# A change to a kernel

A Trainium2 kernel in raw Bass. Each change is traced through the code before it is run; then its result is given, and at the end why.

## The inputs

From the reference program:

~~~python
kernel_name = 'mk_adaln_attn_ffn_d2_seqx_r4_6bc801'
~~~

The reference program's inputs, by name, type and shape:

~~~text
x: float32 [2, 1024, 256]
itok_B_0_6: int32 [2]
itok_B_0_7: int32 [2]
itok_Sx32_0_1023: int32 [1024, 32]
condB_uprev: float32 [2]
itok_B_0_8: int32 [2]
mask_SxS_bk0: bool [1024, 1024]
mask_Sx32_bk1: bool [1024, 32]
L0_cond_down_w: float32 [8, 256, 128]
L0_cond_down_b: float32 [8, 128]
L0_cond_up_w: float32 [8, 128, 256]
L0_cond_up_b: float32 [8, 256]
L0_cond_ln_g: float32 [8, 256]
L0_cond_ln_b: float32 [8, 256]
L0_attn_key: float32 [4, 256, 256]
L0_attn_value: float32 [4, 256, 256]
L0_attn_time_maa_x: float32 [256]
L0_attn_time_maa_w: float32 [256]
L0_attn_time_maa_k: float32 [256]
L0_attn_time_maa_v: float32 [256]
L0_attn_time_maa_r: float32 [256]
L0_attn_time_maa_w1: float32 [256, 128]
L0_attn_time_maa_w2: float32 [4, 32, 256]
L0_attn_time_decay: float32 [256]
L0_attn_time_decay_w1: float32 [256, 64]
L0_attn_time_decay_w2: float32 [64, 256]
L0_attn_time_faaaa: float32 [4, 64]
L0_attn_W_r: float32 [256, 256]
L0_attn_W_k: float32 [256, 256]
L0_attn_W_v: float32 [256, 256]
L0_attn_W_o: float32 [256, 256]
L0_attn_ln_w: float32 [256]
L0_attn_ln_b: float32 [256]
L0_cond2_W1: float32 [256, 1024]
L0_cond2_b1: float32 [1024]
L0_cond2_W2: float32 [1024, 192]
L0_cond2_b2: float32 [192]
L0_cond2_We: float32 [8, 1024, 64]
L0_cond2_be: float32 [8, 64]
L0_ffn_Wg: float32 [256, 8]
L0_ffn_W1: float32 [8, 256, 1024]
L0_ffn_b1: float32 [8, 1024]
L0_ffn_W2: float32 [8, 1024, 256]
L0_ffn_b2: float32 [8, 256]
L1_cond_Wq: float32 [256, 256]
L1_cond_bq: float32 [256]
L1_cond_Wk: float32 [256, 256]
L1_cond_bk: float32 [256]
L1_cond_Wv: float32 [256, 256]
L1_cond_bv: float32 [256]
L1_cond_Wo: float32 [256, 256]
L1_cond_bo: float32 [256]
L1_attn_Wq: float32 [256, 16, 64]
L1_attn_Wk: float32 [256, 16, 64]
L1_attn_Wv: float32 [256, 16, 64]
L1_attn_Wo: float32 [16, 64, 256]
L1_cond2_W1: float32 [10, 256, 64]
L1_cond2_b1: float32 [10, 64]
L1_cond2_W2: float32 [10, 64, 256]
L1_cond2_b2: float32 [10, 256]
L1_cond2_gamma: float32 [10, 256]
L1_cond2_beta: float32 [10, 256]
L1_ffn_W_r: float32 [256, 256]
L1_ffn_W_k: float32 [256, 256]
L1_ffn_W_v: float32 [256, 256]
L1_ffn_mu_r: float32 [256]
L1_ffn_mu_k: float32 [256]
~~~

## The kernel

This version passes the check below. Parts that the changes do not touch are left out, as marked.

~~~python
from contextlib import ExitStack
import numpy as np
import concourse.bass as bass
from concourse import mybir
F32 = mybir.dt.float32
BF16 = mybir.dt.bfloat16
I32 = mybir.dt.int32
U32 = mybir.dt.uint32
U8 = mybir.dt.uint8
ALU = mybir.AluOpType
ACT = mybir.ActivationFunctionType
AX = mybir.AxisListType
P = 128
B = 2
S = 1024
D = 256
N = B * S
NT = N // P
TB_ = S // P
E = 8
FH = 1024
CAP = 512
ENG = ("pe", "act", "dve", "pool", "sp")
class Prog:
    def __init__(self, nc, ctx):
        self.nc, self.ctx = nc, ctx
        self.q = {e: [] for e in ENG}
        self.n = {}
        self.seen = {e: {} for e in ENG}
        self.sem = {}
        self.k = 0
        self.bar = []
        self.phase("p0")
    def new_sem(self, name):
        self.k += 1
        s = self.ctx.enter_context(self.nc.semaphore(f"{name}_{self.k}"))
        self.n[s] = 0
        return s
    def phase(self, name):
        for e in ("pe", "act", "dve", "pool"):
            self.sem[e] = self.new_sem(f"{name}_{e}")
    def wait(self, e, *hs):
        for h in hs:
            if h is None:
                continue
            if isinstance(h, list):
                self.wait(e, *h)
                continue
            s, v = h
            if self.seen[e].get(s, 0) < v:
                self.seen[e][s] = v
                self.q[e].append(lambda eng, s=s, v=v: eng.wait_ge(s, v))
    def op(self, e, fn, *waits, inc=True):
        self.wait(e, *waits)
        if not inc:
            self.q[e].append(lambda eng: fn(eng))
            return None
        s = self.sem[e]
        self.n[s] += 1
        self.q[e].append(lambda eng, s=s: fn(eng).then_inc(s, 1))
        return (s, self.n[s])
    def dma(self, e, sem, fn, *waits):
        self.wait(e, *waits)
        self.n[sem] += 16
        self.q[e].append(lambda eng, s=sem: fn(eng).then_inc(s, 16))
        return (sem, self.n[sem])
    def barrier(self, name):
        last = [(self.sem[e], self.n[self.sem[e]]) for e in ("pe", "act", "dve", "pool")]
        last = [h for h in last if h[1]]
        self.bar = last
        for e in ("pe", "act", "dve", "pool"):
            self.wait(e, *last)
        self.phase(name)
        return last
class Arena:
    def __init__(self, t, size):
        self.t, self.size, self.lo, self.hi = t, size, 0, size
    def up(self, n, dt=F32):
        a, self.lo = self.lo, self.lo + n
        assert self.lo <= self.hi, (self.lo, self.hi)
        v = self.t[:, a:a + n]
        return v if dt == F32 else v.bitcast(dt)
    def down(self, n):
        self.hi -= n
        assert self.lo <= self.hi, (self.lo, self.hi)
        return self.t[:, self.hi:self.hi + n]
CV = ["maa_x", "maa_w", "maa_k", "maa_v", "maa_r", "decay", "faaaa", "ln_w", "ln_b", "bq", "bk", "mu_r", "mu_k", "bo"]
CIDX = {n: 2 * i for i, n in enumerate(CV)}
CB1 = 2 * len(CV)
NCV = CB1 + 8 + 64
def build(nc, a, out, dbg=None):
    with ExitStack() as ctx:
        pr = Prog(nc, ctx)
        op, dma = pr.op, pr.dma
        WORDS = 52600
        arena = Arena(ctx.enter_context(nc.sbuf_tensor("arena", [P, WORDS], F32)), WORDS)
        PS = ctx.enter_context(nc.psum_tensor("PS", [P, 8, 512], F32))
        bank_free = [[] for _ in range(8)]
        bank_at = [0]
        def bank():
            i = bank_at[0]
            bank_at[0] = (i + 1) % 8
            return i, bank_free[i]
        def mm(out_, lhsT, rhs, start, stop, waits=(), inc=None):
            return op("pe", lambda e: e.matmul(out_, lhsT, rhs, start=start, stop=stop), *waits,
                      inc=stop if inc is None else inc)
        ident = arena.up(P)
# ... lines 108 to 111 left out
        X = arena.up(NT * D).rearrange("p (t c) -> p t c", t=NT)
# ... lines 113 to 117 left out
        def cv(name, c):
            i = CIDX[name] + c
            return cvec[:, i:i + 1]
# ... lines 121 to 127 left out
        def load_id(i, n):
            def f(e):
                regs[i] = e.value_load(ids[0:1, i:i + 1], min_val=0, max_val=n - 1)
            pr.wait("sp", h_ids)
            pr.q["sp"].append(f)
        def load(sem, dst, src, *waits):
            return dma("sp", sem, lambda e: e.dma_start(dst, src), *waits)
        def load_by(sem, dst, src_of, i, *waits):
            return dma("sp", sem, lambda e: e.dma_start(dst, src_of(regs[i])), *waits)
        def kmaj(name, c=2):
            return a[name].rearrange("(c p) n -> p c n", c=c)
        base0 = arena.lo
        Xg = nc.dram_tensor("xg", (2 * E * CAP, D), F32, kind="Internal").ap()
        Ye = nc.dram_tensor("ye", (E * CAP, D), F32, kind="Internal").ap()
        s_x = pr.new_sem("s_x")
        def adapter(tag, bi, K, n_ids, idx0, down, down_b, up, up_b, gb, srcT, dstT, waits, wb):
            sem = pr.new_sem("s_ad")
            wd, wu, small, bub, zT, xb, y, st = wb
            load_id(idx0 + bi, n_ids)
            load_by(sem, wd, lambda r: a[down].rearrange("e (c p) k -> e p c k", c=2)[bass.ds(r, 1)].rearrange("e p c k -> (e p) c k"), idx0 + bi, *waits)
            load_by(sem, wu[0:K], lambda r: a[up][bass.ds(r, 1)].rearrange("e k h -> (e k) h"), idx0 + bi)
            load_by(sem, small, lambda r: a[gb][bass.ds(r, 1)].rearrange("e p c -> (e p) c"), idx0 + bi)
            h_w = load_by(sem, bub, lambda r: a[up_b][bass.ds(r, 1)].rearrange("e h -> (e h)").partition_broadcast(P), idx0 + bi)
            xs = X[:, TB_ * bi:TB_ * bi + TB_, :]
            h_xb = op("pool", lambda e: e.tensor_tensor(xb, xs, bub.unsqueeze(1).broadcast_to([P, TB_, D]), ALU.add), h_w, *waits)
            hz = []
            for n in range(2):
# ... lines 155 to 189 left out
        def adapter_space(K):
            return (arena.up(2 * K).rearrange("p (c k) -> p c k", c=2), arena.up(D), arena.up(8)[:, 0:5], arena.up(D),
                    arena.up(S), arena.up(TB_ * D).rearrange("p (t c) -> p t c", t=TB_),
                    arena.up(TB_ * D).rearrange("p (t c) -> p t c", t=TB_), arena.up(96))
        def to_T(src, dst, waits, eng="act"):
            last = []
            for g in range(2):
                for c in range(2):
                    i, fr = bank()
                    for j in range(4):
                        t = 4 * g + j
                        h = op("pe", lambda e, i=i, j=j, t=t, c=c: e.transpose(PS[:, i, P * j:P * j + P], src[:, t, P * c:P * c + P], ident), fr, waits, inc=(j == 3))
                    if eng == "act":
                        h = op("act", lambda e, i=i, c=c, g=g: e.copy(dst[:, c, 512 * g:512 * g + 512], PS[:, i, :]), h)
# ... lines 204 to 208 left out
        def finish():
            last = [(pr.sem[e], pr.n[pr.sem[e]]) for e in ("pe", "act", "dve", "pool") if pr.n[pr.sem[e]]] or pr.bar
            s_o = pr.new_sem("s_o")
            for b in range(B):
                h = dma("sp", s_o, lambda e, b=b: e.dma_start(out.rearrange("(t p) c -> p t c", p=P)[:, TB_ * b:TB_ * b + TB_, :], X[:, TB_ * b:TB_ * b + TB_, :]), last)
            pr.wait("sp", h)
            with nc.Block() as block:
                for name, eng in (("sync", "sp"), ("tensor", "pe"), ("scalar", "act"), ("vector", "dve"), ("gpsimd", "pool")):
                    def run(e, items=pr.q[eng]):
                        for it in items:
                            it(e)
                    {"sync": block.sync, "tensor": block.tensor, "scalar": block.scalar, "vector": block.vector, "gpsimd": block.gpsimd}[name](run)
# ... lines 221 to 258 left out
        arena.lo = mark2
        def full():
            return arena.up(2 * S).rearrange("p (c s) -> p c s", c=2)
# ... lines 262 to 269 left out
        KR, RR = full(), full()
        rp = full()
        Wb = arena.up(P)
        PB = arena.up(P)
        TD = arena.up(16).rearrange("p (c n) -> p c n", c=2)
        KD = [arena.up(S) for _ in range(2)]
        AT = arena.up(16 * P).rearrange("p (n h t) -> p n h t", n=8, h=2)
        KE = mT
# ... lines 278 to 283 left out
        for b in range(B):
# ... lines 285 to 383 left out
            for dl in range(16):
                L = 16 - dl
# ... lines 386 to 504 left out
        bar = pr.barrier("c")
        if dbg == "x0":
            return finish()
        arena.lo = base0
        CN = arena.up(4 * S).bitcast(BF16).rearrange("p (t k) -> p t k", t=TB_)
        PM = arena.up(2 * S).bitcast(U8).rearrange("p (t k) -> p t k", t=TB_)
# ... lines 511 to 516 left out
        NEX = 2
# ... lines 518 to 520 left out
        def get_w(e_, waits=()):
            load(s_ex[e_ % NEX], exw[e_ % NEX][0], a["L0_ffn_W1"][e_].rearrange("(c p) n -> p c n", c=2), *waits)
            h_ex[e_] = load(s_ex[e_ % NEX], exw[e_ % NEX][1], a["L0_ffn_W2"][e_].rearrange("(f p) n -> p f n", f=8))
# ... lines 524 to 539 left out
        h2 = op("pool", lambda e: e.tensor_copy(pkmf, pkm), h_pk)
# ... lines 541 to 543 left out
        def count(eng, t, j, h):
            col = pkf[:, t, j:j + 1]
            if j == 0:
                return op(eng, lambda e: e.tensor_scalar(CN[:, t, :], iota, col, None, ALU.is_equal), h_pkf)
            if eng == "dve":
                return op(eng, lambda e: e.scalar_tensor_tensor(out=CN[:, t, :], in0=iota, scalar=col, in1=CN[:, t, :], op0=ALU.is_equal, op1=ALU.add), h)
            h = op(eng, lambda e: e.tensor_scalar(hit, iota, col, None, ALU.is_equal), h)
            return op(eng, lambda e: e.tensor_tensor(CN[:, t, :], CN[:, t, :], hit, ALU.add), h)
        cn_h = [None] * TB_
        cn_work = {"pool": [(t, j) for t in range(2) for j in range(32)], "dve": [(t, j) for t in range(2, 8) for j in range(32)]}
        def pump(eng, n):
            for _ in range(min(n, len(cn_work[eng]))):
                t, j = cn_work[eng].pop(0)
                cn_h[t] = count(eng, t, j, cn_h[t])
# ... lines 558 to 563 left out
        hb = [arena.up(8 * 512).rearrange("p (f s) -> p f s", f=8) for _ in range(2)]
        hb_rd = [[], []]
        xT_h = [to_T(X[:, TB_ * b:TB_ * b + TB_, :], xT1[b], [], "dve") for b in range(B)]
        def mlp_hidden(src, s0, w, bias, func, dst, waits):
            last = None
            for f in range(8):
                i, fr = bank()
                for k in range(2):
                    h = mm(PS[:, i, :], w[:, k, P * f:P * f + P], src[:, k, s0:s0 + 512], k == 0, k == 1, [fr, waits])
                last = op("act", lambda e, i=i, f=f: e.activation(dst[:, f, :], PS[:, i, :], func, bias=cvec[:, bias + f:bias + f + 1]), h)
                bank_free[i] = [last]
            return last
        def mlp_out(src, w, bias, dst, waits, dwaits):
            hs_ = []
            for t in range(0, 4, 2):
                i, fr = bank()
                for j in range(2):
                    for f in range(8):
                        h = mm(PS[:, i, D * j:D * j + D], src[:, f, P * (t + j):P * (t + j) + P], w[:, f, :], f == 0, f == 7, [fr, waits])
                h2 = op("dve", lambda e, i=i, t=t: e.tensor_tensor(dst[:, t:t + 2, :], PS[:, i, :].rearrange("p (a c) -> p a c", a=2), bias.unsqueeze(1).broadcast_to([P, 2, D]), ALU.add), h, dwaits)
                bank_free[i] = [h2]
                hs_.append(h2)
            return h, hs_
# ... lines 587 to 603 left out
        def ra(n):
            at[0] += n
            return rt[:, at[0] - n:at[0]]
        def v8(z):
            return z.rearrange("p (t e) -> p t e", e=8)
        PR, M8, OH, PQ = ra(128), ra(128), ra(256), ra(256)
        IX = ra(128).bitcast(U32)
        IXF = ra(32).rearrange("p (k t) -> p k t", k=2)
        BS = ra(256)
        s1, s2, wk, posk, keep, sl, tk = (ra(32).rearrange("p (k t) -> p k t", k=2) for _ in range(7))
        cnt = ra(8)
        WK = ra(32).rearrange("p (k t) -> p k t", k=2)
        SI = ra(32).bitcast(I32).rearrange("p (k t) -> p k t", k=2)
        GI = ra(32).bitcast(I32).rearrange("p (k t) -> p k t", k=2)
# ... lines 618 to 621 left out
        LG = v8(PS[:, i, 0:128])
        def dv(fn, *w):
            return op("dve", fn, *w)
        mx = s1.rearrange("p k t -> p (k t)")[:, 0:16]
        sm = s2.rearrange("p k t -> p (k t)")[:, 0:16]
# ... lines 627 to 651 left out
        TOT = PS[:, i, 256:512].rearrange("p (k t e) -> p k t e", k=2, t=16)
# ... lines 653 to 658 left out
        h2 = dv(lambda e, i=i: e.tensor_tensor(PQ, PS[:, i, 0:256], BS, ALU.add), h0_)
        bank_free[i] = [h2]
        h2 = dv(lambda e: e.tensor_tensor(PQv[:, 1], PQv[:, 1], cnt.unsqueeze(1).broadcast_to([P, 16, 8]), ALU.add), h2, h1)
        h2 = dv(lambda e: e.tensor_tensor(PQ, PQ, OH, ALU.mult), h2)
        h2 = dv(lambda e: e.tensor_reduce(posk, PQv, AX.X, ALU.add), h2)
        h3 = dv(lambda e: e.tensor_scalar(keep, posk, float(CAP), None, ALU.is_lt), h2)
# ... lines 665 to 689 left out
        def get_x(e_):
            h_xg[e_] = load(s_xg[e_ % 2], xg[e_ % 2], Xg[CAP * e_:CAP * e_ + CAP, :].rearrange("(t p) c -> p t c", p=P), h_sc, xg_rd[e_ % 2])
# ... lines 692 to 694 left out
        for e_ in range(E + 1):
            pump("dve", 10)
            if e_ < E:
                u = e_ % 2
                T_ = []
# ... lines 700 to 736 left out
        def phase_e():
            arena.lo = e_mark
            arena.hi = hi0
            FP = [nc.dram_tensor(f"parts{k}", (3, D, S), BF16, kind="Internal").ap() for k in range(4)]
            Wq4, Wk4, Wv4, Wo4 = (arena.up(2 * D).rearrange("p (c n) -> p c n", c=2) for _ in range(4))
            bvb = arena.up(D)
            xT4 = arena.up(2 * S).rearrange("p (c s) -> p c s", c=2)
            K6 = [arena.up(8 * S).bitcast(BF16).rearrange("p (h s) -> p h s", h=16) for _ in range(2)]
            Q6 = [arena.up(8 * P).bitcast(BF16).rearrange("p (h s) -> p h s", h=16) for _ in range(2)]
# ... lines 746 to 766 left out
            SP_, LD_ = ub[:, 4:6], ub[:, 6:8]
            h_one = [op("pool", lambda e, v=v: e.memset(v[:, :, :, 16:17], 1.0)) for v in V4]
            QF = X4T[0]
            HM = X4T[1].rearrange("p c s -> p (c s)").bitcast(BF16).rearrange("p (k c s) -> p k c s", k=2, c=2)
            LO = Oc.rearrange("p t c -> p (t c)")[:, 0:S].bitcast(BF16).rearrange("p (c s) -> p c s", c=2)
# ... lines 772 to 811 left out
                    bank_free[i] = [hV]
            pr.barrier("e2")
            SBK, PBK, OBK = [(0, 1), (2, 3)], [4, 5, 6], 7
            s_fr, p_fr, o_fr = [[], []], [[], [], []], []
            sb_fr, pt_fr, ab_fr = [[], [], []], [[], [], []], [[], []]
            q_fr = [[], []]
            h_q6, h_ab = {}, {}
            def get_q(m):
                b, t = m // TB_, m % TB_
                for g, part in enumerate((0, 0, 1, 0, 2, 1)):
                    h_q6[m] = dma("sp", s_q6[m % 2], lambda e, g=g, part=part, b=b, t=t, m=m: e.dma_start(
                        Q6[m % 2][16 * g:16 * g + 16], FP[2 * b][part].rearrange("(h r) s -> r h s", r=16)[:, :, P * t:P * t + P]), q_fr[m % 2], h_fp[2 * b])
            def bias(m):
                b, t = m // TB_, m % TB_
                A, T = Ab[m % 2], Tb
                c_ = CN[:, t, :]
                hh = op("pool", lambda e: e.tensor_scalar(A, c_, 1.0, None, ALU.max), ab_fr[m % 2])
                hh = op("act", lambda e: e.activation(A, A, ACT.Ln), hh)
                h2 = op("pool", lambda e: e.tensor_scalar(T, c_, 1.0, None, ALU.min), h_ab.get(m - 1))
                h2 = op("pool", lambda e: e.tensor_scalar(T, T, 1.0, -1e30, ALU.subtract, ALU.mult), h2)
                hh = op("pool", lambda e: e.tensor_tensor(A, T, A, ALU.subtract), h2, hh)
                hh = op("pool", lambda e: e.tensor_scalar(A, A, SP_[:, b:b + 1], None, ALU.mult), hh, h_u)
                h2 = op("pool", lambda e: e.tensor_scalar(T, PM[:, t, :], -1.0, 1.0, ALU.mult, ALU.add), hh)
                h2 = op("pool", lambda e: e.tensor_scalar(T, T, LD_[:, b:b + 1], None, ALU.mult), h2)
                h_ab[m] = op("pool", lambda e: e.tensor_tensor(A, A, T, ALU.add), h2)
# ... lines 837 to 845 left out
            def scores(z):
                m, h_ = items[z]
                b = m // TB_
                bk = SBK[z % 2]
                for n in range(2):
                    h = mm(PS[:, bk[n], :], Q6[m % 2][0:96, h_, :], K6[b][0:96, h_, 512 * n:512 * n + 512], True, True, [s_fr[z % 2], h_q6[m], h_k6[b]], inc=(n == 1))
                if h_ == 15:
                    q_fr[m % 2] = [h]
                    if m + 2 < B * TB_:
                        get_q(m + 2)
                ps = PS[:, bk[0]:bk[0] + 2, :].rearrange("p a s -> p (a s)")
                sbt, acc = Sb[z % 3], mr[:, z % 4:z % 4 + 1]
                h = dv(lambda e: e.tensor_tensor_reduce(sbt, ps, Ab[m % 2], 1.0, 3e38, ALU.add, ALU.min, acc), h, sb_fr[z % 3], h_ab[m], mr_rd.get(z - 4))
                s_fr[z % 2] = [h]
                if h_ == 15:
                    ab_fr[m % 2] = [h]
                h = op("act", lambda e: e.activation(sbt, sbt, ACT.Exp, bias=acc, scale=-1.0), h)
                mr_rd[z] = h
                st_[z] = h
            def turn(z):
                sbt, ptt = Sb[z % 3], Pt[z % 3]
                hs_ = []
                for g in range(2):
                    u = (2 * z + g) % 3
                    i = PBK[u]
                    for j in range(4):
                        k = 4 * g + j
                        h = op("pe", lambda e, i=i, j=j, k=k: e.transpose(PS[:, i, P * j:P * j + P], sbt[:, P * k:P * k + P], ident), p_fr[u], st_[z], inc=(j == 3))
                    eng = "dve" if (g == 0 and z % 8 != 7) else "act"
                    if eng == "dve":
                        h2 = dv(lambda e, i=i: e.tensor_copy(ptt[:, 0:512], PS[:, i, :]), h, pt_fr[z % 3])
                    else:
                        h2 = op("act", lambda e, i=i, g=g: e.copy(ptt[:, 512 * g:512 * g + 512], PS[:, i, :]), h, pt_fr[z % 3])
                    p_fr[u] = [h2]
                    hs_.append(h2)
                sb_fr[z % 3] = [h]
                st_[z] = hs_
            def values(z):
                nonlocal o_fr
                m, h_ = items[z]
                b, t = m // TB_, m % TB_
                o = PS[:, OBK, 17 * h_:17 * h_ + 17]
                for k in range(8):
                    h = mm(o, Pt[z % 3][:, P * k:P * k + P], V4[b][:, k, h_, :], k == 0, k == 7, [st_[z], o_fr])
                pt_fr[z % 3] = [h]
                if h_ == 15:
                    ov = PS[:, OBK, 0:272].rearrange("p (h j) -> p h j", h=16)
                    h = dv(lambda e: e.reciprocal(rc, ov[:, :, 16]), h)
                    h = dv(lambda e: e.tensor_tensor(Oc[:, t, :].rearrange("p (h j) -> p h j", h=16), ov[:, :, 0:16], rc.unsqueeze(2).broadcast_to([P, 16, 16]), ALU.mult), h, oc_fr)
                    o_fr = [h]
                    return h
            mr_rd = {}
            oc_fr = []
            hx4T = []
            NZ = len(items)
            for z in range(NZ + 2):
                if z < NZ:
                    if items[z][1] == 4 and items[z][0] + 1 < B * TB_:
                        bias(items[z][0] + 1)
                    scores(z)
                if 1 <= z <= NZ:
                    turn(z - 1)
                if z >= 2:
                    h = values(z - 2)
                    m, h_ = items[z - 2]
                    if h_ == 15 and m % TB_ == TB_ - 1:
                        b = m // TB_
                        Ot = (Tb2 if b else Tb1)
                        last = []
# ... lines 915 to 945 left out
        def phase_f():
            arena.lo = base0
            fbar = pr.bar
            Wq5, Wk5, Wv5 = (arena.up(2 * FH).rearrange("p (c n) -> p c n", c=2) for _ in range(3))
            Wo5 = arena.up(8 * D).rearrange("p (f n) -> p f n", f=8)
            qT, kT5 = (arena.up(8 * S).rearrange("p (f s) -> p f s", f=8) for _ in range(2))
            v5 = arena.up(8 * FH).rearrange("p (t n) -> p t n", t=8)
            sk = arena.up(8 * 64).rearrange("p (f g) -> p f g", f=8)
            sv = arena.up(FH)
            gT = arena.up(2 * 64).rearrange("p (c g) -> p c g", c=2)
            band = arena.up(768)
            Sb = [arena.up(449) for _ in range(3)]
            Se = [arena.up(321) for _ in range(2)]
            Pb = [arena.up(512) for _ in range(3)]
            Pt = [arena.up(512) for _ in range(2)]
            sm = arena.up(32)
            mr = arena.up(8)
            yk = arena.up(FH)
            yT = arena.up(FH).rearrange("p (f s) -> p f s", f=8)
            s_f = pr.new_sem("s_f")
            for w_, n_ in ((Wq5, "Wq"), (Wk5, "Wk"), (Wv5, "Wv")):
                load(s_f, w_, kmaj("L1_attn_" + n_), fbar)
            load(s_f, band, a["k_band"])
            h_w5 = load(s_f, Wo5, a["L1_attn_Wo"].rearrange("(f p) n -> p f n", f=8))
            hz = [op("pool", lambda e, z=z: e.memset(z, 0.0)) for z in Sb + Se + Pb + [sv]]
            hz = [hz[-1]]
            proj_rd = []
            bfree = {i: [] for i in range(8)}
            y_fr, yk_rd, yT_rd = [[], []], [], []
            sb_fr, se_fr, pb_fr, pt_fr = [[], [], []], [[], []], [[], [], []], [[], []]
            sm_rd = [[], []]
            ring = [0]
            def pbank():
                i = 3 + ring[0] % 3
                ring[0] += 1
                return i
            for b in range(B):
# ... lines 983 to 985 left out
                cyc = [0]
                def nb():
                    i = cyc[0] % 8
                    cyc[0] += 1
                    return i
                for w_, dst, sc in ((Wq5, qT, -0.125), (Wk5, kT5, 1.0)):
                    for f in range(8):
                        for n in range(2):
                            i = nb()
                            for k in range(2):
                                h = mm(PS[:, i, :], w_[:, k, P * f:P * f + P], xb_[:, k, 512 * n:512 * n + 512], k == 0, k == 1, [bfree[i], h_w5])
                            o = dst[:, f, 512 * n:512 * n + 512]
                            if cyc[0] % 2:
                                h = op("act", lambda e, i=i, o=o, sc=sc: e.mul(o, PS[:, i, :], sc), h, proj_rd)
                            else:
                                h = dv(lambda e, i=i, o=o, sc=sc: e.tensor_scalar(o, PS[:, i, :], sc, None, ALU.mult), h, proj_rd)
                            bfree[i] = [h]
                            hp.append(h)
                for t in range(8):
                    for n in range(2):
                        i = nb()
# ... lines 1007 to 1032 left out
                def geom(t):
                    k0 = max(t - 1, 0)
                    k1 = min(t + 2, 8)
                    return k0, k1, P * (k1 - k0)
                def scores(z):
                    t, h_ = items[z]
                    k0, k1, nk = geom(t)
                    i = z % 3
                    rows = slice(64 * (h_ % 2), 64 * (h_ % 2) + 64)
                    f = h_ // 2
                    mm(PS[:, i, 0:nk], qT[rows, f, P * t:P * t + P], kT5[rows, f, P * k0:P * k1], True, True, [bfree[i], hp], inc=False)
                    h = mm(PS[:, i, nk:nk + 64], qT[rows, f, P * t:P * t + P], sk[rows, f, :], True, True)
                    w = nk + 64
                    if nk == 384:
                        sbt, frs, u, bnd = Sb[z % 3], sb_fr, z % 3, band[:, 0:448]
                    else:
                        sbt, frs, u = Se[z % 2], se_fr, z % 2
                        bnd = band[:, 128:448] if t == 0 else band[:, 448:768]
                    acc = mr[:, z % 8:z % 8 + 1]
                    pbt = Pb[z % 3]
                    smc = sm[:, 16 * (t % 2) + h_:16 * (t % 2) + h_ + 1]
                    h = dv(lambda e: e.tensor_tensor_reduce(sbt[:, 0:w], PS[:, i, 0:w], bnd, 1.0, 0.0, ALU.add, ALU.min, acc), h, frs[u], hz, state.get(("e", z - 8)))
                    bfree[i] = [h]
                    h = op("act", lambda e: e.activation(pbt[:, 0:w + 1], sbt[:, 0:w + 1], ACT.Exp, bias=acc, scale=-1.0, accum_out=smc), h, pb_fr[z % 3], sm_rd[t % 2] if h_ == 0 else None)
                    frs[u] = [h]
                    state["e", z] = h
                def turn(z):
                    t, h_ = items[z]
                    k0, k1, nk = geom(t)
                    nj = k1 - k0 + 1
                    i = pbank()
                    pbt, ptt = Pb[z % 3], Pt[z % 2]
                    for j in range(nj):
                        h = op("pe", lambda e, j=j: e.transpose(PS[:, i, P * j:P * j + P], pbt[:, P * j:P * j + P], ident), bfree[i], state["e", z], inc=(j == nj - 1))
                    pb_fr[z % 3] = [h]
                    if z % 2:
                        h = op("act", lambda e: e.copy(ptt[:, 0:P * nj], PS[:, i, 0:P * nj]), h, pt_fr[z % 2])
                    else:
                        h = dv(lambda e: e.tensor_copy(ptt[:, 0:P * nj], PS[:, i, 0:P * nj]), h, pt_fr[z % 2])
                    bfree[i] = [h]
                    state["t", z] = h
                def values(z):
                    nonlocal yk_rd, yT_rd
                    t, h_ = items[z]
                    k0, k1, nk = geom(t)
                    nj = k1 - k0 + 1
                    i = 6 + h_ // 8
                    o = PS[:, i, 64 * (h_ % 8):64 * (h_ % 8) + 64]
                    for j in range(nj):
                        rhs = v5[:, k0 + j, 64 * h_:64 * h_ + 64] if j < nj - 1 else sv[:, 64 * h_:64 * h_ + 64]
                        h = mm(o, Pt[z % 2][:, P * j:P * j + P], rhs, j == 0, j == nj - 1, [state["t", z], bfree[i]])
                    pt_fr[z % 2] = [h]
                    if h_ % 8 < 7:
                        return
                    g = h_ // 8
                    rr = sm[:, 16 * (t % 2) + 8 * g:16 * (t % 2) + 8 * g + 8]
                    h2 = dv(lambda e: e.reciprocal(rr, rr), state["e", z])
                    h = dv(lambda e: e.tensor_tensor(yk[:, 512 * g:512 * g + 512].rearrange("p (h j) -> p h j", h=8), PS[:, i, :].rearrange("p (h j) -> p h j", h=8), rr.unsqueeze(2).broadcast_to([P, 8, 64]), ALU.mult), h, h2, yk_rd if g == 0 else None)
                    bfree[i] = [h]
                    state["y", g] = h
                    if g == 0:
                        return
                    sm_rd[t % 2] = [h]
                    last = []
                    for gg in range(2):
                        ii = pbank()
                        for j in range(4):
                            h = op("pe", lambda e, ii=ii, j=j, gg=gg: e.transpose(PS[:, ii, P * j:P * j + P], yk[:, 512 * gg + P * j:512 * gg + P * j + P], ident), bfree[ii], state["y", 0], state["y", 1], inc=(j == 3))
                        h3 = op("act", lambda e, ii=ii, gg=gg: e.copy(yT[:, 4 * gg:4 * gg + 4, :], PS[:, ii, :].rearrange("p (f s) -> p f s", f=4)), h, yT_rd)
                        bfree[ii] = [h3]
                        last.append(h3)
                    yk_rd = [h]
                    ii = pbank()
                    for k in range(8):
                        h = mm(PS[:, ii, 0:D], yT[:, k, :], Wo5[:, k, :], k == 0, k == 7, [bfree[ii], last])
                    yT_rd = [h]
                    xs = X[:, TB_ * b + t, :]
                    h = dv(lambda e: e.tensor_tensor(xs, xs, PS[:, ii, 0:D], ALU.add), h)
                    bfree[ii] = [h]
                NZ = len(items)
                for z in range(NZ + 2):
                    if z < NZ:
                        scores(z)
                    if 1 <= z <= NZ:
                        turn(z - 1)
                    if z >= 2:
                        values(z - 2)
                proj_rd = [(pr.sem[e], pr.n[pr.sem[e]]) for e in ("pe", "act", "dve")]
        phase_f()
        pr.barrier("g")
        if dbg == "x2":
            return finish()
        def phase_g():
# ... lines 1126 to 1137 left out
            R = arena.up(TB_ * D).rearrange("p (t c) -> p t c", t=TB_)
# ... lines 1139 to 1182 left out
def layouts(i):
# ... lines 1184 to 1192 left out
    def col(v):
        return v.reshape(-1, P).T
# ... lines 1195 to 1200 left out
    def gb(g, b, bd):
        e = g.shape[0]
        pad = np.zeros((e, P, 1), np.float32)
        pad[:, :bd.shape[1], 0] = bd
        return np.concatenate([g.reshape(e, 2, P).transpose(0, 2, 1), b.reshape(e, 2, P).transpose(0, 2, 1), pad], axis=2)
# ... lines 1206 to 1224 left out
    NEG = np.float32(-1e9)
# ... lines 1226 to 1233 left out
def kernel(**inputs):
    import concourse.bacc as _bacc
    from concourse.bass_utils import run_bass_kernel_spmd as _run
    nc = _bacc.Bacc("TRN2", target_bir_lowering=False, num_devices=1)
    arrays, aps = {}, {}
    for name, v in layouts(inputs).items():
        arrays[f"in_{name}"] = v
        aps[name] = nc.dram_tensor(f"in_{name}", v.shape, mybir.dt.from_np(v.dtype), kind="ExternalInput").ap()
    out = nc.dram_tensor("out_0", (N, D), F32, kind="ExternalOutput").ap()
    build(nc, aps, out)
    r = _run(nc, [arrays], core_ids=[0])
    return r.results[0]["out_0"].reshape(B, S, D)
~~~

## The check

Each version is built for the chip and then run in the instruction-level simulator with its race detector on. The run must end, and the outputs must be finite and agree with the reference within bounds. A version can fail by a data race, a semaphore race, a deadlock, NaN or inf, wrong values, a read of memory that it has not written, or a refusal by the build. The simulator fills memory that was never written with NaN and refuses most reads of bytes that still belong to an earlier tile.

## Change 1, to the kernel above

~~~diff
--- before.py
+++ after.py
@@ -738,7 +738,8 @@
             arena.lo = e_mark
             arena.hi = hi0
             FP = [nc.dram_tensor(f"parts{k}", (3, D, S), BF16, kind="Internal").ap() for k in range(4)]
-            Wq4, Wk4, Wv4, Wo4 = (arena.up(2 * D).rearrange("p (c n) -> p c n", c=2) for _ in range(4))
+            Wall = arena.up(8 * D)
+            Wq4, Wk4, Wv4, Wo4 = (Wall[:, 2 * D * j:2 * D * j + 2 * D].rearrange("p (c n) -> p c n", c=2) for j in range(4))
             bvb = arena.up(D)
             xT4 = arena.up(2 * S).rearrange("p (c s) -> p c s", c=2)
             K6 = [arena.up(8 * S).bitcast(BF16).rearrange("p (h s) -> p h s", h=16) for _ in range(2)]
@@ -812,8 +813,12 @@
                     bank_free[i] = [hV]
             pr.barrier("e2")
             SBK, PBK, OBK = [(0, 1), (2, 3)], [4, 5, 6], 7
-            s_fr, p_fr, o_fr = [[], []], [[], [], []], []
-            sb_fr, pt_fr, ab_fr = [[], [], []], [[], [], []], [[], []]
+            s_fr, p_fr = [[], []], [[], [], []]
+            h_oz = dv(lambda e: e.memset(PS[:, OBK, :], 0.0), pr.bar)
+            p_at = [0]
+            OT = Wall[:, 0:512]
+            Pt = Pt + [xT4[:, 1, :]]
+            sb_fr, pt_fr, ab_fr = [[], [], []], [[] for _ in range(4)], [[], []]
             q_fr = [[], []]
             h_q6, h_ab = {}, {}
             def get_q(m):
@@ -863,52 +868,68 @@
                 mr_rd[z] = h
                 st_[z] = h
             def turn(z):
-                sbt, ptt = Sb[z % 3], Pt[z % 3]
+                sbt, ptt = Sb[z % 3], Pt[z % 4]
                 hs_ = []
                 for g in range(2):
-                    u = (2 * z + g) % 3
+                    u = p_at[0] % 3
+                    p_at[0] += 1
                     i = PBK[u]
                     for j in range(4):
                         k = 4 * g + j
                         h = op("pe", lambda e, i=i, j=j, k=k: e.transpose(PS[:, i, P * j:P * j + P], sbt[:, P * k:P * k + P], ident), p_fr[u], st_[z], inc=(j == 3))
                     eng = "dve" if (g == 0 and z % 8 != 7) else "act"
                     if eng == "dve":
-                        h2 = dv(lambda e, i=i: e.tensor_copy(ptt[:, 0:512], PS[:, i, :]), h, pt_fr[z % 3])
+                        h2 = dv(lambda e, i=i: e.tensor_copy(ptt[:, 0:512], PS[:, i, :]), h, pt_fr[z % 4])
                     else:
-                        h2 = op("act", lambda e, i=i, g=g: e.copy(ptt[:, 512 * g:512 * g + 512], PS[:, i, :]), h, pt_fr[z % 3])
+                        h2 = op("act", lambda e, i=i, g=g: e.copy(ptt[:, 512 * g:512 * g + 512], PS[:, i, :]), h, pt_fr[z % 4])
                     p_fr[u] = [h2]
                     hs_.append(h2)
                 sb_fr[z % 3] = [h]
                 st_[z] = hs_
             def values(z):
-                nonlocal o_fr
+                nonlocal o_fr, ot_rd
                 m, h_ = items[z]
                 b, t = m // TB_, m % TB_
-                o = PS[:, OBK, 17 * h_:17 * h_ + 17]
+                g = h_ // 4
                 for k in range(8):
-                    h = mm(o, Pt[z % 3][:, P * k:P * k + P], V4[b][:, k, h_, :], k == 0, k == 7, [st_[z], o_fr])
-                pt_fr[z % 3] = [h]
-                if h_ == 15:
-                    ov = PS[:, OBK, 0:272].rearrange("p (h j) -> p h j", h=16)
+                    for d in range(2):
+                        r = 32 * ((h_ + d) % 4)
+                        h = mm(PS[r:r + 17, OBK, P * g:P * g + P], V4[b][:, k, h_ + d, :], Pt[(z + d) % 4][:, P * k:P * k + P], k == 0, k == 7, [st_[z], st_[z + 1], o_fr[g]], inc=(k == 7 and d == 1))
+                pt_fr[z % 4] = [h]
+                pt_fr[(z + 1) % 4] = [h]
+                if h_ % 4 == 2:
+                    h = op("act", lambda e: e.copy(OT[:, P * g:P * g + P], PS[:, OBK, P * g:P * g + P]), h, ot_rd)
+                    o_fr[g] = [h]
+                    ot_h.append(h)
+                if h_ == 14:
+                    u = p_at[0] % 3
+                    p_at[0] += 1
+                    i = PBK[u]
+                    for j in range(4):
+                        h = op("pe", lambda e, j=j: e.transpose(PS[:, i, P * j:P * j + P], OT[:, P * j:P * j + P], ident), p_fr[u], ot_h[-4:], inc=(j == 3))
+                    ot_rd = [h]
+                    ov = PS[:, i, :].rearrange("p (h j) -> p h j", h=16)
                     h = dv(lambda e: e.reciprocal(rc, ov[:, :, 16]), h)
                     h = dv(lambda e: e.tensor_tensor(Oc[:, t, :].rearrange("p (h j) -> p h j", h=16), ov[:, :, 0:16], rc.unsqueeze(2).broadcast_to([P, 16, 16]), ALU.mult), h, oc_fr)
-                    o_fr = [h]
+                    p_fr[u] = [h]
                     return h
+            ot_rd, ot_h = [], []
+            o_fr = [h_oz] * 4
             mr_rd = {}
             oc_fr = []
             hx4T = []
             NZ = len(items)
-            for z in range(NZ + 2):
+            for z in range(NZ + 4):
                 if z < NZ:
                     if items[z][1] == 4 and items[z][0] + 1 < B * TB_:
                         bias(items[z][0] + 1)
                     scores(z)
-                if 1 <= z <= NZ:
-                    turn(z - 1)
-                if z >= 2:
-                    h = values(z - 2)
-                    m, h_ = items[z - 2]
-                    if h_ == 15 and m % TB_ == TB_ - 1:
+                if 2 <= z < NZ + 2:
+                    turn(z - 2)
+                if z >= 4 and z % 2 == 0:
+                    h = values(z - 4)
+                    m, h_ = items[z - 4]
+                    if h_ == 14 and m % TB_ == TB_ - 1:
                         b = m // TB_
                         Ot = (Tb2 if b else Tb1)
                         last = []
@@ -948,7 +969,7 @@
             fbar = pr.bar
             Wq5, Wk5, Wv5 = (arena.up(2 * FH).rearrange("p (c n) -> p c n", c=2) for _ in range(3))
             Wo5 = arena.up(8 * D).rearrange("p (f n) -> p f n", f=8)
-            qT, kT5 = (arena.up(8 * S).rearrange("p (f s) -> p f s", f=8) for _ in range(2))
+            kT5 = arena.up(8 * S).rearrange("p (f s) -> p f s", f=8)
             v5 = arena.up(8 * FH).rearrange("p (t n) -> p t n", t=8)
             sk = arena.up(8 * 64).rearrange("p (f g) -> p f g", f=8)
             sv = arena.up(FH)
@@ -957,23 +978,23 @@
             Sb = [arena.up(449) for _ in range(3)]
             Se = [arena.up(321) for _ in range(2)]
             Pb = [arena.up(512) for _ in range(3)]
-            Pt = [arena.up(512) for _ in range(2)]
-            sm = arena.up(32)
+            Pt = [arena.up(512) for _ in range(4)]
+            dg = [arena.up(P) for _ in range(3)]
+            qz = [arena.up(16 * P).rearrange("p (h s) -> p h s", h=16) for _ in range(2)]
+            sm = arena.up(8)
             mr = arena.up(8)
-            yk = arena.up(FH)
             yT = arena.up(FH).rearrange("p (f s) -> p f s", f=8)
             s_f = pr.new_sem("s_f")
             for w_, n_ in ((Wq5, "Wq"), (Wk5, "Wk"), (Wv5, "Wv")):
                 load(s_f, w_, kmaj("L1_attn_" + n_), fbar)
             load(s_f, band, a["k_band"])
             h_w5 = load(s_f, Wo5, a["L1_attn_Wo"].rearrange("(f p) n -> p f n", f=8))
-            hz = [op("pool", lambda e, z=z: e.memset(z, 0.0)) for z in Sb + Se + Pb + [sv]]
+            hz = [op("pool", lambda e, z=z: e.memset(z, 0.0)) for z in Sb + Se + Pb + qz + [sv]]
             hz = [hz[-1]]
             proj_rd = []
             bfree = {i: [] for i in range(8)}
-            y_fr, yk_rd, yT_rd = [[], []], [], []
-            sb_fr, se_fr, pb_fr, pt_fr = [[], [], []], [[], []], [[], [], []], [[], []]
-            sm_rd = [[], []]
+            yT_rd, dg_rd, qz_rd = [], [[], [], []], [[], []]
+            sb_fr, se_fr, pb_fr, pt_fr = [[], [], []], [[], []], [[], [], []], [[] for _ in range(4)]
             ring = [0]
             def pbank():
                 i = 3 + ring[0] % 3
@@ -988,19 +1009,18 @@
                     i = cyc[0] % 8
                     cyc[0] += 1
                     return i
-                for w_, dst, sc in ((Wq5, qT, -0.125), (Wk5, kT5, 1.0)):
-                    for f in range(8):
-                        for n in range(2):
-                            i = nb()
-                            for k in range(2):
-                                h = mm(PS[:, i, :], w_[:, k, P * f:P * f + P], xb_[:, k, 512 * n:512 * n + 512], k == 0, k == 1, [bfree[i], h_w5])
-                            o = dst[:, f, 512 * n:512 * n + 512]
-                            if cyc[0] % 2:
-                                h = op("act", lambda e, i=i, o=o, sc=sc: e.mul(o, PS[:, i, :], sc), h, proj_rd)
-                            else:
-                                h = dv(lambda e, i=i, o=o, sc=sc: e.tensor_scalar(o, PS[:, i, :], sc, None, ALU.mult), h, proj_rd)
-                            bfree[i] = [h]
-                            hp.append(h)
+                for f in range(8):
+                    for n in range(2):
+                        i = nb()
+                        for k in range(2):
+                            h = mm(PS[:, i, :], Wk5[:, k, P * f:P * f + P], xb_[:, k, 512 * n:512 * n + 512], k == 0, k == 1, [bfree[i], h_w5])
+                        o = kT5[:, f, 512 * n:512 * n + 512]
+                        if cyc[0] % 2:
+                            h = op("act", lambda e, i=i, o=o: e.copy(o, PS[:, i, :]), h, proj_rd)
+                        else:
+                            h = dv(lambda e, i=i, o=o: e.tensor_copy(o, PS[:, i, :]), h, proj_rd)
+                        bfree[i] = [h]
+                        hp.append(h)
                 for t in range(8):
                     for n in range(2):
                         i = nb()
@@ -1034,14 +1054,28 @@
                     k0 = max(t - 1, 0)
                     k1 = min(t + 2, 8)
                     return k0, k1, P * (k1 - k0)
+                def queries(t):
+                    for g in range(2):
+                        i = pbank()
+                        for f in range(4):
+                            for k in range(2):
+                                h = mm(PS[:, i, P * f:P * f + P], Wq5[:, k, P * (4 * g + f):P * (4 * g + f) + P], xb_[:, k, P * t:P * t + P], k == 0, k == 1, [bfree[i]], inc=(f == 3 and k == 1))
+                        ha = dv(lambda e, i=i, g=g: e.tensor_scalar(qz[t % 2][0:64, 8 * g:8 * g + 8:2, :], PS[0:64, i, :].rearrange("p (f s) -> p f s", f=4), -0.125, None, ALU.mult), h, hz, qz_rd[t % 2])
+                        hb = op("act", lambda e, i=i, g=g: e.mul(qz[t % 2][64:128, 8 * g + 1:8 * g + 8:2, :], PS[64:128, i, :].rearrange("p (f s) -> p f s", f=4), -0.125), h, hz, qz_rd[t % 2])
+                        bfree[i] = [ha, hb]
+                    state["q", t] = [ha, hb]
                 def scores(z):
                     t, h_ = items[z]
                     k0, k1, nk = geom(t)
                     i = z % 3
-                    rows = slice(64 * (h_ % 2), 64 * (h_ % 2) + 64)
                     f = h_ // 2
-                    mm(PS[:, i, 0:nk], qT[rows, f, P * t:P * t + P], kT5[rows, f, P * k0:P * k1], True, True, [bfree[i], hp], inc=False)
-                    h = mm(PS[:, i, nk:nk + 64], qT[rows, f, P * t:P * t + P], sk[rows, f, :], True, True)
+                    q_ = qz[t % 2][:, h_, :]
+                    mm(PS[:, i, 0:nk], q_, kT5[:, f, P * k0:P * k1], True, True, [bfree[i], hp, state["q", t]], inc=False)
+                    h = mm(PS[:, i, nk:nk + 64], q_, sk[:, f, :], True, True)
+                    if h_ == 15:
+                        qz_rd[t % 2] = [h]
+                        if t + 2 < 8:
+                            queries(t + 2)
                     w = nk + 64
                     if nk == 384:
                         sbt, frs, u, bnd = Sb[z % 3], sb_fr, z % 3, band[:, 0:448]
@@ -1050,74 +1084,76 @@
                         bnd = band[:, 128:448] if t == 0 else band[:, 448:768]
                     acc = mr[:, z % 8:z % 8 + 1]
                     pbt = Pb[z % 3]
-                    smc = sm[:, 16 * (t % 2) + h_:16 * (t % 2) + h_ + 1]
+                    smc = sm[:, z % 8:z % 8 + 1]
                     h = dv(lambda e: e.tensor_tensor_reduce(sbt[:, 0:w], PS[:, i, 0:w], bnd, 1.0, 0.0, ALU.add, ALU.min, acc), h, frs[u], hz, state.get(("e", z - 8)))
                     bfree[i] = [h]
-                    h = op("act", lambda e: e.activation(pbt[:, 0:w + 1], sbt[:, 0:w + 1], ACT.Exp, bias=acc, scale=-1.0, accum_out=smc), h, pb_fr[z % 3], sm_rd[t % 2] if h_ == 0 else None)
+                    h = op("act", lambda e: e.activation(pbt[:, 0:w + 1], sbt[:, 0:w + 1], ACT.Exp, bias=acc, scale=-1.0, accum_out=smc), h, pb_fr[z % 3], state.get(("d", z - 8)))
                     frs[u] = [h]
                     state["e", z] = h
+                def scale(z):
+                    smc, d_ = sm[:, z % 8:z % 8 + 1], dg[z % 3]
+                    h = dv(lambda e: e.reciprocal(smc, smc), state["e", z])
+                    h = op("pool", lambda e: e.tensor_scalar(d_, ident, smc, 1.0, ALU.mult, ALU.mult), h, dg_rd[z % 3])
+                    state["d", z] = h
                 def turn(z):
                     t, h_ = items[z]
                     k0, k1, nk = geom(t)
                     nj = k1 - k0 + 1
                     i = pbank()
-                    pbt, ptt = Pb[z % 3], Pt[z % 2]
+                    pbt, ptt = Pb[z % 3], Pt[z % 4]
                     for j in range(nj):
-                        h = op("pe", lambda e, j=j: e.transpose(PS[:, i, P * j:P * j + P], pbt[:, P * j:P * j + P], ident), bfree[i], state["e", z], inc=(j == nj - 1))
+                        h = mm(PS[:, i, P * j:P * j + P], pbt[:, P * j:P * j + P], dg[z % 3], True, True, [bfree[i], state["d", z]], inc=(j == nj - 1))
                     pb_fr[z % 3] = [h]
+                    dg_rd[z % 3] = [h]
                     if z % 2:
-                        h = op("act", lambda e: e.copy(ptt[:, 0:P * nj], PS[:, i, 0:P * nj]), h, pt_fr[z % 2])
+                        h = op("act", lambda e: e.copy(ptt[:, 0:P * nj], PS[:, i, 0:P * nj]), h, pt_fr[z % 4])
                     else:
-                        h = dv(lambda e: e.tensor_copy(ptt[:, 0:P * nj], PS[:, i, 0:P * nj]), h, pt_fr[z % 2])
+                        h = dv(lambda e: e.tensor_copy(ptt[:, 0:P * nj], PS[:, i, 0:P * nj]), h, pt_fr[z % 4])
                     bfree[i] = [h]
                     state["t", z] = h
                 def values(z):
-                    nonlocal yk_rd, yT_rd
+                    nonlocal yT_rd
                     t, h_ = items[z]
                     k0, k1, nk = geom(t)
                     nj = k1 - k0 + 1
-                    i = 6 + h_ // 8
-                    o = PS[:, i, 64 * (h_ % 8):64 * (h_ % 8) + 64]
+                    f = h_ // 2
+                    i = 6 + f // 4
                     for j in range(nj):
-                        rhs = v5[:, k0 + j, 64 * h_:64 * h_ + 64] if j < nj - 1 else sv[:, 64 * h_:64 * h_ + 64]
-                        h = mm(o, Pt[z % 2][:, P * j:P * j + P], rhs, j == 0, j == nj - 1, [state["t", z], bfree[i]])
-                    pt_fr[z % 2] = [h]
-                    if h_ % 8 < 7:
+                        for d in range(2):
+                            hd = h_ + d
+                            w_ = v5[:, k0 + j, 64 * hd:64 * hd + 64] if j < nj - 1 else sv[:, 64 * hd:64 * hd + 64]
+                            o = PS[64 * d:64 * d + 64, i, P * (f % 4):P * (f % 4) + P]
+                            h = mm(o, w_, Pt[(z + d) % 4][:, P * j:P * j + P], j == 0, j == nj - 1, [state["t", z], state["t", z + 1], bfree[i]], inc=(j == nj - 1 and d == 1))
+                    pt_fr[z % 4] = [h]
+                    pt_fr[(z + 1) % 4] = [h]
+                    if f % 4 < 3:
                         return
-                    g = h_ // 8
-                    rr = sm[:, 16 * (t % 2) + 8 * g:16 * (t % 2) + 8 * g + 8]
-                    h2 = dv(lambda e: e.reciprocal(rr, rr), state["e", z])
-                    h = dv(lambda e: e.tensor_tensor(yk[:, 512 * g:512 * g + 512].rearrange("p (h j) -> p h j", h=8), PS[:, i, :].rearrange("p (h j) -> p h j", h=8), rr.unsqueeze(2).broadcast_to([P, 8, 64]), ALU.mult), h, h2, yk_rd if g == 0 else None)
-                    bfree[i] = [h]
-                    state["y", g] = h
+                    g = f // 4
+                    h3 = op("act", lambda e: e.copy(yT[:, 4 * g:4 * g + 4, :], PS[:, i, :].rearrange("p (f s) -> p f s", f=4)), h, yT_rd)
+                    bfree[i] = [h3]
+                    state["y", g] = h3
                     if g == 0:
                         return
-                    sm_rd[t % 2] = [h]
-                    last = []
-                    for gg in range(2):
-                        ii = pbank()
-                        for j in range(4):
-                            h = op("pe", lambda e, ii=ii, j=j, gg=gg: e.transpose(PS[:, ii, P * j:P * j + P], yk[:, 512 * gg + P * j:512 * gg + P * j + P], ident), bfree[ii], state["y", 0], state["y", 1], inc=(j == 3))
-                        h3 = op("act", lambda e, ii=ii, gg=gg: e.copy(yT[:, 4 * gg:4 * gg + 4, :], PS[:, ii, :].rearrange("p (f s) -> p f s", f=4)), h, yT_rd)
-                        bfree[ii] = [h3]
-                        last.append(h3)
-                    yk_rd = [h]
                     ii = pbank()
                     for k in range(8):
-                        h = mm(PS[:, ii, 0:D], yT[:, k, :], Wo5[:, k, :], k == 0, k == 7, [bfree[ii], last])
+                        h = mm(PS[:, ii, 0:D], yT[:, k, :], Wo5[:, k, :], k == 0, k == 7, [bfree[ii], state["y", 0], state["y", 1]])
                     yT_rd = [h]
                     xs = X[:, TB_ * b + t, :]
                     h = dv(lambda e: e.tensor_tensor(xs, xs, PS[:, ii, 0:D], ALU.add), h)
                     bfree[ii] = [h]
+                queries(0)
+                queries(1)
                 NZ = len(items)
-                for z in range(NZ + 2):
+                for z in range(NZ + 4):
                     if z < NZ:
                         scores(z)
                     if 1 <= z <= NZ:
-                        turn(z - 1)
-                    if z >= 2:
-                        values(z - 2)
-                proj_rd = [(pr.sem[e], pr.n[pr.sem[e]]) for e in ("pe", "act", "dve")]
+                        scale(z - 1)
+                    if 2 <= z < NZ + 2:
+                        turn(z - 2)
+                    if z >= 4 and z % 2 == 0:
+                        values(z - 4)
+                proj_rd = [(pr.sem[e], pr.n[pr.sem[e]]) for e in ("pe", "act", "dve", "pool")]
         phase_f()
         pr.barrier("g")
         if dbg == "x2":
~~~

### Trace

1. Hunks, in order.
 - Phase_e weights: one `Wall` of 8·256 words, sliced into four.
 - After barrier e2: bank 7 is memset, `OT = Wall[:, 0:512]`, `Pt` gains `xT4[:, 1, :]`, `pt_fr` has 4 entries, `p_at` counts the PBK banks.
 - Phase_e `turn`/`values`: 4 Pt slots; two heads per call, output transposed into bank 7 at partitions 32·(h%4), columns 128·(h//4); `OT` is copied out and transposed back through PBK.
 - Phase_e loop: `turn(z-2)`, `values(z-4)` on even z.
 - Phase_f allocation: `qT` and `yk` go; `qz`, `dg`, two more Pt and `sm` of 8 come.
 - K projection only; new `queries(t)` through banks 3-5.
 - Phase_f `scores` contracts over all 128 rows; new `scale`; `turn` multiplies by `dg`; `values` writes feature-major into banks 6/7 and copies to `yT`.
 - Phase_f loop depth grows; `proj_rd` includes pool.

2. `Wall`. It covers the same 2048 words with four 512-word slices at 512·j, so layout and size are unchanged. `OT` is the old Wq4. Its last visible role is projection; both batches' K6 and V4 exist before `pr.barrier("e2")`, and ACT waits on that barrier. The projection body and the base of the old Pt list are left out, so other aliases of `xT4` cannot be ruled in or out. No printed line after e2 names `xT4` but the one that adds `xT4[:, 1, :]` to `Pt`.

3. Bank 7 contents. `op("act", lambda e: e.copy(OT[:, P * g:P * g + P], PS[:, OBK, P * g:P * g + P]), h, ot_rd)` reads all 128 partitions, but matmuls write only 17 of each 32. Who writes partitions 17-31? `h_oz`, a memset of the whole bank, ordered before the first matmul by `o_fr = [h_oz] * 4`. A matmul leaves data on inactive partitions untouched (the Trainium skill's PSUM page), so they stay 0. `o_fr[g]` is first a tuple and later a list; `wait` takes both.

4. Accumulation groups. For each k, d=0 and d=1 alternate, at h=0 in quadrants 0 and 1, at h=2 in quadrants 2 and 3. Each start flag clears bits per bank × quadrant, so open groups do not meet. Group g=1 in quadrant 0 starts only after g=0 there finished all 8 k on the in-order PE. The finished data stays. Starts 64 and 96 with 17 rows lie in one column tile.

5. Bank conflict in bank 7: the copy of group g reads it while the next `values` writes group g+1 in the same quadrants, and `o_fr[g+1]` names an older copy. Does anything order them? With `values(2)` in trip 6, the OT copy is queued on ACT in trip 6. `values(4)` comes in trip 8 and waits for `st_[4]` and `st_[5]`. `turn(5)` ran in trip 7, and its g=1 half is always ACT (`eng = "dve" if (g == 0 and ...) else "act"`). Its handle is a higher count of the same ACT semaphore, reachable only once the OT copy has also incremented. So the PE waits for the copy. The same distance holds at h=14 to the next m: the copy in trip 18, `turn(17)` in trip 19, `values(16)` in trip 20.

6. Phase_e return path. OT's row 32·(h%4)+c in block h//4 becomes column 32·h+c, and `"p (h j) -> p h j", h=16` gives j=32; column 16 is the sum. `ot_h[-4:]` holds the four copies of this m. `ot_rd` guards the next copy, `p_fr[u]` the bank.

7. Phase_e pipeline slots. `turn(z)` runs in trip z+2 and writes Pt[z%4]. For z=4 the freeing call is `values(0)` in trip 4, `turn(4)` is in trip 6. For z=5 `values(0)` also sets `pt_fr[1]`, `turn(5)` is in trip 7. Sb[z%3]: `turn(z-3)` is in trip z-1, before `scores(z)`. Last: NZ=256, trips to 259; trip 257 does `turn(255)`, trip 258 `values(254)`, which covers 255. The output block's test changes to h_==14 and matches. Its body is left out. Waits point only to earlier-queued work, so no cycle arises.

8. `queries`. Features of block 4g+f are heads 8g+2f and 8g+2f+1. DVE writes rows 0:64 of heads 8g, 8g+2, ..., ACT rows 64:128 of the odd ones; both slices have 4 heads. They read one PSUM bank at once: is that a collision? Partitions 0-63 and 64-127 are different quadrants, which the PSUM page gives as clean. Weights: the PE already waited on `h_w5` in the K projection. `bfree[i]` holds both evacuations.

9. `qz` zero halves. Pool memsets are in `hz`, `sv` remains last, and the Pool semaphore's final count needs every memset. `ha` and `hb` wait on it; the PE waits on `state["q", t]`. Later writes touch only the same halves. So the 128-row contraction adds zero times the other head, finite. Reuse: `qz_rd[t % 2] = [h]` is set at head 15 before `queries(t+2)`; across b it persists.

10. `scale` and `turn`. `smc` slot z%8: exp(z), then reciprocal, then the Pool product; exp(z+8) waits for `state ("d", z)`, made in trip z+1. Pool's operands are SBUF only. `dg[z%3]`: `turn(z-3)` in trip z-1 precedes `scale(z)` in trip z+1. `pbt.T @ dg` puts pbt[q,key]/sum[q] at [key,q], which is right. For b=1 the early `sm` and `mr` slots lack a state entry if `state` is fresh; the first ACT and DVE K copies wait on `proj_rd`, now with Pool, so older readers are done.

11. Phase_f `values`. Output rows 64·d of block f are head 2f+d, the layout `yT` had. The two groups lie in different quadrants. Bank 6 is read by `h3` only after f=3; f=4 goes to bank 7, and the next t's f=0 waits on `bfree[6]`. `yT_rd` guards `yT`, and `Wo5`'s matmul waits on both `state["y"]`. Last: NZ=128, trip 129 `turn(127)`, trip 130 `values(126)`. The removed yk waits belong to a removed buffer; the removed sum wait is replaced by `state.get(("d", z - 8))`.

12. Space and operands. Removed: 8192+1024+24 words; added: 1024+384+4096. Phase_f shrinks. `xb_` is read longer than before; its definition is left out, and no printed line overwrites it.

13. Weighing: no fault follows from printed lines. The riskiest new access is the ACT read of bank 7 beside the PE's writes of the next group, closed by the ACT copy in `turn(z+1)` that `values(z)` waits on through `st_[z + 1]`. What remains is the hidden aliasing of `xT4` and the unseen output block. The forecast is a pass.

Verdict before the run: it passes the check (chance of passing: 77 in 100).

### Result

The version passed the check.

## Why change 1 passed

A near version was refused by the build:

~~~text
ValueError: I-21583 (InstTensorScalarPtr): ins[0], tensor 'PS', is in PSUM, which the Pool engine (nc.gpsimd) cannot read or write, and the compiler refuses it. Issue this instruction on nc.vector or nc.scalar, or give it a tensor in SBUF
  line 220, in finish: {"sync": block.sync, "tensor": block.tensor, "scalar": block.scalar, "vector": block.vector, "gpsimd": block.gpsimd}[name](run)
  line 219, in run: it(e)
  line 60, in <lambda>: self.q[e].append(lambda eng, s=s: fn(eng).then_inc(s, 1))
[cut]
~~~

From that version to this one:

~~~diff
--- before.py
+++ after.py
@@ -1061,9 +1061,8 @@
                             for k in range(2):
                                 h = mm(PS[:, i, P * f:P * f + P], Wq5[:, k, P * (4 * g + f):P * (4 * g + f) + P], xb_[:, k, P * t:P * t + P], k == 0, k == 1, [bfree[i]], inc=(f == 3 and k == 1))
-                        for r in range(2):
-                            rows = slice(64 * r, 64 * r + 64)
-                            h2 = op("pool", lambda e, i=i, g=g, rows=rows, r=r: e.tensor_scalar(qz[t % 2][rows, 8 * g + r:8 * g + 8:2, :], PS[rows, i, :].rearrange("p (f s) -> p f s", f=4), -0.125, 1.0, ALU.mult, ALU.mult), h, hz, qz_rd[t % 2])
-                        bfree[i] = [h2]
-                    state["q", t] = h2
+                        ha = dv(lambda e, i=i, g=g: e.tensor_scalar(qz[t % 2][0:64, 8 * g:8 * g + 8:2, :], PS[0:64, i, :].rearrange("p (f s) -> p f s", f=4), -0.125, None, ALU.mult), h, hz, qz_rd[t % 2])
+                        hb = op("act", lambda e, i=i, g=g: e.mul(qz[t % 2][64:128, 8 * g + 1:8 * g + 8:2, :], PS[64:128, i, :].rearrange("p (f s) -> p f s", f=4), -0.125), h, hz, qz_rd[t % 2])
+                        bfree[i] = [ha, hb]
+                    state["q", t] = [ha, hb]
                 def scores(z):
                     t, h_ = items[z]
~~~

The change could most easily have broken where `queries(t)` empties its PSUM bank into `qz`. The source is `PS[0:64, i, :]` and `PS[64:128, i, :]`, so the engine must be one that reaches PSUM. The passing lines use `dv(...tensor_scalar...)` for the even heads and `op("act", ...e.mul...)` for the odd ones.

The near version issued both copies as `op("pool", ... e.tensor_scalar(... PS[rows, i, :] ...))`. The build refused it: `ins[0], tensor 'PS', is in PSUM, which the Pool engine (nc.gpsimd) cannot read or write`. The rule is in the message, and the Trainium skill's PSUM page states it too. The same change keeps a Pool `tensor_scalar` in `scale`, where `ident`, `smc` and `d_` are all SBUF.

With two engines emptying one bank, one handle no longer covers both reads. `bfree[i] = [ha, hb]` and `state["q", t] = [ha, hb]` carry both. DVE reads partitions 0-63 and ACT 64-127, which are different quadrants; the PSUM page measures that as clean. Dropping either handle was not run.

The trace in hindsight. The forecast was right. Step 8 bears most on the near version: it names DVE and ACT as the readers of the `queries` bank and closes the shared-bank doubt by quadrants. It does not state that Pool cannot read PSUM; step 10 only notes that Pool's operands in `scale` are SBUF. Step 5's chain recounts: copy in trip 6, `turn(5)` in trip 7, `values(4)` in trip 8. Step 12's words recount to 9240 removed and 5504 added.

Steps 2, 7, 10 and 12 lean on left-out lines: aliases of `xT4`, the output block, `state` and `xb_`. The pass settles those doubts for the checker, not for a chip.

To carry over. When PSUM evacuation moves between engines, check that each new reader can access PSUM and, if two engines split a bank, that they read different quadrants or that their reads are ordered, and that the bank's release and the consumer wait for both.
